# A change to a kernel

A Trainium2 kernel in raw Bass. Each change is traced through the code before it is run; then its result is given, and at the end why.

## The inputs

From the reference program:

~~~python
kernel_name = 'mk_seq_preln_d1_jaxref_r4_4f9719'
~~~

The reference program's inputs, by name, type and shape:

~~~text
L0_attn_x: float32 [8, 512, 256]
L0_attn_Wq: float32 [256, 256]
L0_attn_bq: float32 [256]
L0_attn_Wk: float32 [256, 256]
L0_attn_bk: float32 [256]
L0_attn_Wv: float32 [256, 256]
L0_attn_bv: float32 [256]
L0_attn_Wo: float32 [256, 256]
L0_attn_bo: float32 [256]
L0_ffn_gate_w: float32 [16, 256]
L0_ffn_Wg: float32 [16, 1024, 256]
L0_ffn_Wu: float32 [16, 1024, 256]
L0_ffn_Wd: float32 [16, 256, 1024]
L0_ffn_Sg: float32 [512, 256]
L0_ffn_Su: float32 [512, 256]
L0_ffn_Sd: float32 [256, 512]
~~~

## The kernel

This version passes the check below. Parts that the changes do not touch are left out, as marked.

~~~python
from contextlib import ExitStack
import numpy as np
import concourse.bass as bass
from concourse import mybir
F32 = mybir.dt.float32
F32R = mybir.dt.float32r
BF16 = mybir.dt.bfloat16
I32 = mybir.dt.int32
U32 = mybir.dt.uint32
ALU = mybir.AluOpType
ACT = mybir.ActivationFunctionType
AX = mybir.AxisListType.X
P = 128
B, S, D = 8, 512, 256
T = B * S
NH, DH = 16, 16
WIN = 64
KD = D // P
NT = S // P
E, I, IS = 16, 1024, 512
CAP = T * 2 // E
BITS = 30
PER = BITS // (B - 2)
CT = CAP // P
KI, KS_ = I // P, IS // P
EPS = 1e-5
SCALE = DH ** -0.5
NEG = -1e30
HQ = 4
# ... lines 30 to 36 stand in the diff
LO = [0] + [P * i - WIN for i in range(1, NT)]
HI = [S] + [min(P * i + P + WIN, S) for i in range(1, NT)]
W = [h - l for l, h in zip(LO, HI)]
WZ = [w + 2 for w in W]
SIDE = ZC + 1
FAR = [0, WIN + SIDE, WIN, WIN]
UPPER = [0, SIDE, SIDE, ZC]
def three(h_l, h_r, l_l, l_r):
    return ((h_l, h_r), (h_l, l_r), (l_l, h_r))
def is_peeled(step, n):
    return isinstance(step, int) and step < n
def wait_alone(eng, tally, sem, value):
    eng.wait_ge(sem, value)
    eng.sem_inc(tally[eng.engine], 1)
def build(nc, d):
    with ExitStack() as ctx:
        def sem(name):
# ... lines 54 to 60 stand in the diff
        d["ht"] = scratch("h_t", (B, P, KD, S))
        ident = ctx.enter_context(nc.sbuf_tensor("ident", [P, P], F32))
        bias = ctx.enter_context(nc.sbuf_tensor("bias_qk", [P, 2, KD], F32))
        eps = ctx.enter_context(nc.sbuf_tensor("eps", [P, 1], F32))
# ... lines 65 to 72 stand in the diff
        project(nc, d, sem, tally, ident, bias, eps, ks, qs, v, mask, ident16)
        attend(nc, d, sem, tally, ks, qs, v, mask, ident16)
        att.close()
        mlp(nc, d, sem, tally, ident, eps)
def mlp(nc, d, sem, tally, ident, eps):
    TT = T // P
    with ExitStack() as ctx:
        def sb(name, shape, dt=F32):
            return ctx.enter_context(nc.sbuf_tensor(name, shape, dt))
        group = sb("group", [P, TT, E, CT], BF16)
        wparts = sb("wparts", [P, TT, E, 3], BF16)
        pm = sb("pm", [P, TT, E], BF16)
        probs = sb("probs", [P, NT, B, E])
        seg = sb("seg_probs", [P, S])
        cur = sb("cur", [P, 1], I32)
        blk = sb("blk", [P, P])
        before = sb("before", [P, P])
        lists = ExpertLists(nc, ctx, sem, pm, group, wparts)
        with ExitStack() as early:
            ht_b = early.enter_context(nc.sbuf_tensor("ht_b", [P, 3, 2, KD, S], F32R))
        weights = ExpertWeights(nc, ctx, sem)
# ... lines 94 to 96 left out
def project(nc, d, sem, tally, ident, bias, eps, ks, qs, vs, mask, ident16):
    with ExitStack() as ctx:
        def sb(name, shape, dt=F32):
            return ctx.enter_context(nc.sbuf_tensor(name, shape, dt))
        w32 = sb("wqkv", [P, 3, KD, D])
        w_hi = sb("wqkv_hi", [P, 3, KD, D], F32R)
        w_lo = sb("wqkv_lo", [P, 3, KD, D], F32R)
        bv = sb("bv", [P, D])
        x = sb("x", [P, 2, NT, D])
        xn = sb("xn", [P, 2, NT, D])
# ... lines 107 to 112 left out
        qk = sb("qk", [P, 2, 4, KD, NT, ZC], F32R)
        m32 = sb("mask32", [P, S + WZ[1]])
        ps_t = ctx.enter_context(nc.psum_tensor("ps_t", [P, KD, S], F32))
        ps_qk = ctx.enter_context(nc.psum_tensor("ps_qk", [P, 4, S], F32))
        ps_v = ctx.enter_context(nc.psum_tensor("ps_v", [P, 2, 2, D], F32))
        w_in = sem("p_w_in")
        i_in = sem("p_i_in")
        m_in = sem("p_m_in")
        x_in = [sem("p_x_in0"), sem("p_x_in1")]
        whi = sem("p_whi")
        ready = sem("p_ready")
# ... lines 124 to 133 left out
        qhi_s = sem("p_qhi")
        qlo_s = sem("p_qlo")
        z_s = sem("p_z")
        v_s = sem("p_v")
        vev_s = sem("p_vev")
        out_s = [sem("p_out0"), sem("p_out1")]
        with nc.Block() as block:
            @block.sync
            def _(sp):
                sp.dma_start(x[:, 0], d["x"][0]).then_inc(x_in[0], 16)
                sp.dma_start(ident[:], d["ident"]).then_inc(i_in, 16)
                for n, w in enumerate(("Wq", "Wk", "Wv")):
                    sp.dma_start(w32[:, n], d[w]).then_inc(w_in, 16)
                sp.dma_start(bias[:, 0], d["bq"]).then_inc(w_in, 16)
                sp.dma_start(bias[:, 1], d["bk"]).then_inc(w_in, 16)
                sp.dma_start(bv[:], d["bv"]).then_inc(w_in, 16)
                sp.dma_start(x[:, 1], d["x"][1]).then_inc(x_in[1], 16)
                sp.dma_start(m32[:], d["mask"]).then_inc(m_in, 16)
                def step(i, h, more):
                    b = i * 2 + h
                    if more:
# ... lines 155 to 182 stand in the diff
                    pool.tensor_copy(rows[:, :, :, P], rows[:, :, 0, 0:1].to_broadcast([P, 4 * KD, NT])).then_inc(z_s, 1)
            @block.scalar
            def _(act):
                act.wait_ge(ready, 1)
                def std_of(b):
                    act.wait_ge(mv_s, b * NT + NT)
                    act.activation(std[:], mv[:, :, 1], ACT.Sqrt, bias=eps[:, 0:1]).then_inc(std_s, 1)
                def hi_parts(b, h):
                    act.wait_ge(tr_s, b + 1)
                    act.activation(xt_hi[:, h], ps_t[:], ACT.Copy).then_inc(thi_s, 1)
                def qk_hi(b, h, first):
# ... lines 194 to 200 stand in the diff
                std_of(0)
                act.wait_ge(w_in, 16 * 6)
                act.activation(w_hi[:], w32[:], ACT.Copy).then_inc(whi, 1)
                hi_parts(0, 0)
                def step(b, h, first, more):
                    if more:
                        std_of(b + 1)
                    qk_hi(b, h, first)
                    if more:
                        hi_parts(b + 1, 1 - h)
                step(0, 0, True, True)
                step(1, 1, True, True)
                with act.Fori(1, B // 2 - 1) as i:
                    step(i * 2, 0, False, True)
                    step(i * 2 + 1, 1, False, True)
                step(B - 2, 0, False, True)
                step(B - 1, 1, False, False)
            @block.vector
            def _(dve):
                def norm(i, h, b, first):
# ... lines 221 to 231 left out
                    for t in range(NT):
                        last = dve.tensor_scalar(xn[:, h, t], x[:, h, t], mv[:, t, 0:1], rstd[:, t:t + 1],
                                                 ALU.subtract, ALU.mult)
# ... lines 235 to 239 left out
                def qk_lo(b, h):
                    for n in range(4):
                        w, m = n // 2, n % 2
                        dve.wait_ge(qhi_s, b * 4 + (n + 1))
                        dve.scalar_tensor_tensor(out=qk[:, h, 2 * w + 1, m, :, 0:P], in0=ps_qk[:, n].rearrange("p (k i) -> p k i", i=P),
                                                 scalar=bias[:, w, m:m + 1], in1=qk[:, h, 2 * w, m, :, 0:P].bitcast(F32),
                                                 op0=ALU.add, op1=ALU.subtract).then_inc(qlo_s, 1)
                def v_out(b):
                    for n in range(2):
                        dve.wait_ge(v_s, b * 2 + (n + 1))
                        dve.tensor_tensor(vs[:, bass.ds(b * NT + 2 * n, 2), :], ps_v[:, n],
                                          bv[:].unsqueeze(1).to_broadcast([P, 2, D]), ALU.add).then_inc(vev_s, 1)
# ... lines 252 to 269 left out
            def _(pe):
# ... lines 271 to 278 left out
                def q_and_k(b, h, first):
                    pe.wait_ge(tlo_s, b + 1)
                    for n in range(4):
# ... lines 282 to 284 left out
                        ms = slice(m * P, (m + 1) * P)
# ... lines 286 to 291 left out
                def v(b, h, first):
                    for n in range(2):
                        if not first:
                            pe.wait_ge(vev_s, b * 2 + (n - 1))
                        for j in range(2):
                            t = 2 * n + j
                            ts = slice(t * P, (t + 1) * P)
# ... lines 299 to 301 left out
                                    last = pe.matmul(ps_v[:, n, j], l, r, start=k_n == 0, stop=k_n == 3 * KD - 1)
                                    k_n += 1
                        last.then_inc(v_s, 1)
                pe.wait_ge(i_in, 16)
                transposes(0, 0, True)
                pe.wait_ge(wlo, 1)
                def step(b, h, first, more):
                    q_and_k(b, h, first)
                    if more:
                        transposes(b + 1, 1 - h, False)
                    v(b, h, first)
                step(0, 0, True, True)
                step(1, 1, False, True)
                with pe.Fori(1, B // 2 - 1) as i:
                    step(i * 2, 0, False, True)
                    step(i * 2 + 1, 1, False, True)
                step(B - 2, 0, False, True)
                step(B - 1, 1, False, False)
def attend(nc, d, sem, tally, ks, qs, vs, mask, ident16):
    with ExitStack() as ctx:
# ... lines 322 to 329 stand in the diff
        on = sb("on", [P, 2, S])
        DC = NH * S // P
        den = sb("den", [P, DC])
        ps_s = ctx.enter_context(nc.psum_tensor("ps_s", [P, RING, S], F32))
        ps_p = ctx.enter_context(nc.psum_tensor("ps_p", [P, 2, 2, S], F32))
        ps_o = ctx.enter_context(nc.psum_tensor("ps_o", [P, S], F32))
        qk_in = [sem(f"a_qk_in{s}") for s in range(UB)]
        ones_s = sem("a_ones")
        v_s = sem("a_v")
        m_in = [sem(f"a_m_in{s}") for s in range(UB)]
        sc_s = sem("a_sc")
        mx_s = sem("a_mx")
        neg_s = sem("a_neg")
        mt_s = sem("a_mt")
        st_s = sem("a_st")
# ... lines 345 to 350 stand in the diff
        rden_s = sem("a_rden")
        rden_out = sem("a_rden_out")
        SCORES = [(j, h) for j in range(NT) for h in range(HQ)]
        TJOBS = [(i, p) for i in range(NT) for p in range(HQ // 2)]
# ... lines 355 to 361 stand in the diff
            return tile[:, ZC * n - WIN - 1:ZC * n - WIN - 1 + WZ[n]]
        def tile_of(tile, n):
            return tile[:, ZC * n:ZC * n + P]
        with nc.Block() as block:
            @block.gpsimd
            def _(pool):
                def near_only(u, i):
                    pool.wait_ge(exp_s, u * SJ + 2 * (i + 1))
                    for n in range(W[i] // WIN):
                        first, sign = (n * (WIN + 1), 1) if n < 2 else (UPPER[i] + (n - 2) * (WIN + 1), -1)
                        part = pt[i][:, u % 2, :, first:first + WIN]
                        last = pool.affine_select(out=part, in_=part, pattern=[[0, HQ], [sign, WIN]], compare_op=ALU.is_ge,
                                                  fill=0.0, base=sign * (n % 2) * WIN, channel_multiplier=-sign)
                    last.then_inc(sel_s, 1)
                def take_v(u):
                    b, t = u // UB, u % UB
                    if u >= 2:
                        pool.wait_ge(av_s, u - 1)
# ... lines 380 to 413 stand in the diff
                def load_den(b):
                    for s in range(2):
                        sp.wait_ge(out_s[s], 16 * (UB // 2) * (b + 1))
                    src = d["ot"][b].rearrange("t (h r) (c i) -> t h r c i", r=32, i=DC)[:, :, DH]
                    sp.dma_start(den[:], src).then_inc(den_in, 16)
                def store_rden(b):
                    sp.wait_ge(rden_s, b + 1)
                    sp.dma_start(d["rden"][b].rearrange("h (c i) -> (h c) i", i=DC), den[:]).then_inc(rden_out, 16)
                    sp.wait_ge(rden_out, b * 16 + 16)
                for u in range(UB):
                    load(u)
                m_rows(0)
                for u in range(NU):
                    b, t = u // UB, u % UB
                    if u + 1 < NU:
                        m_rows(u + 1)
                    if u + UB < NU:
                        sp.wait_ge(st_s, (u + 1) * SJ)
                        load(u + UB)
                    if u >= 1:
                        store(u - 1)
                    if b >= 1 and t == 1:
                        load_den(b - 1)
                    if b >= 1 and t == 3:
                        store_rden(b - 1)
                store(NU - 1)
                for h in range(2):
                    sp.wait_ge(out_s[h], 16 * NU // 2)
            @block.vector
            def _(dve):
                def maxima(u):
                    if u >= 2:
                        dve.wait_ge(neg_s, 2 * (u - 1))
                    for g, (j, h) in enumerate(SCORES):
# ... lines 448 to 464 stand in the diff
                for u in range(NU):
                    maxima(u)
                    if u >= 9 and u % UB == 1:
                        reciprocals((u - 9) // UB)
                reciprocals(B - 2)
            @block.scalar
            def _(act):
                def out_rows(u):
                    act.wait_ge(av_s, u + 1)
                    if u >= 2:
                        act.wait_ge(out_s[u % 2], 16 * (u // 2))
                    act.activation(on[:, u % 2], ps_o[:], ACT.Copy).then_inc(nrm_s, 1)
                for u in range(NU):
                    for n, (i, p) in enumerate(TJOBS):
                        act.wait_ge(st_s, u * SJ + n + 1)
                        if n == 0 and u >= 2:
                            act.wait_ge(av_s, u - 1)
                        dst, src = pt[i][:, u % 2, 2 * p:2 * p + 2], ps_p[:, n % 2]
                        if i in (1, 2):
                            dst = dst.rearrange("p r (s c) -> p r s c", s=2)[:, :, :, 0:ZC]
                            src = src[:, :, 0:2 * ZC].rearrange("p r (s c) -> p r s c", s=2)
                        elif i == NT - 1:
                            dst, src = dst[:, :, 0:WZ[i]], src[:, :, 0:WZ[i]]
                        act.activation(dst, src, ACT.Exp, scale=SCALE).then_inc(exp_s, 1)
                        if n == 0 and u >= 2:
                            out_rows(u - 2)
                out_rows(NU - 2)
                out_rows(NU - 1)
            @block.tensor
            def _(pe):
                def score(u, g):
                    b, t = u // UB, u % UB
                    j, h = SCORES[g]
                    n = u * SG + g
                    if g == 0:
# ... lines 500 to 508 stand in the diff
                    pe.matmul(out, q, k, start=True, stop=True).then_inc(sc_s, 1)
                def exponents(u, n):
# ... lines 511 to 517 stand in the diff
                        for r in range(2):
# ... lines 519 to 527 stand in the diff
                        else:
                            last = pe.matmul(out[:, 0:WZ[i]], k, window(q, i), start=True, stop=True)
                    last.then_inc(st_s, 1)
                def near(rows, v, p, i):
                    out = ps_o[rows, LO[i]:HI[i]]
                    if i < NT - 1:
                        pe.matmul(out.rearrange("p (k c) -> p k c", c=WIN), v,
                                  p.rearrange("p (k c) -> p k c", c=WIN + 1)[:, :, 0:WIN],
                                  start=False, stop=True, skip_group_check=True)
                    else:
                        pe.matmul(out[:, 0:WIN], v, p[:, 0:WIN], start=False, stop=True, skip_group_check=True)
                        pe.matmul(out[:, WIN:W[i]], v, p[:, WIN + 1:W[i] + 1], start=False, stop=True, skip_group_check=True)
                def times_v(u, i):
                    s = u % 2
                    if i == 0:
                        pe.wait_ge(exp_s, (u + 1) * SJ)
                        pe.wait_ge(v_s, u + 1)
                        if u >= 1:
                            pe.wait_ge(nrm_s, u)
                    else:
                        pe.wait_ge(sel_s, u * (NT - 1) + i)
                    for h in range(HQ):
                        rows, v = slice(32 * h, 32 * h + 32), vx[:, s, i, h * VW:(h + 1) * VW]
                        if i == 0:
                            pe.matmul(ps_o[rows, 0:N0], v, pt[0][:, s, h, 0:N0], start=True, stop=True, skip_group_check=True)
                        else:
                            near(rows, v, pt[i][:, s, h], i)
                    for h in range(HQ):
                        rows, v = slice(32 * h, 32 * h + 32), vx[:, s, i, h * VW:(h + 1) * VW]
                        if i == 0:
                            last = pe.matmul(ps_o[rows, N0:S], v[0:1], pt[0][0:1, s, h, N0:S], start=False, stop=True,
                                             skip_group_check=True)
                        else:
                            z = FAR[i]
                            last = pe.matmul(ps_o[rows, 0:1], v, pt[i][:, s, h, z:z + 1], start=False, stop=True,
# ... lines 563 to 569 left out
                for u in range(NU):
                    for n in range(SJ):
                        if u + 2 < NU:
# ... lines 573 to 577 left out
                for i in range(NT):
                    times_v(NU - 1, i)
def front(nc, d, sem, tally, ident, eps, group, wparts, pm, probs, seg_probs, cur, blk, before, lists, weights, ht_b):
    SWC = 2 * KD * IS + KS_ * D
# ... lines 582 to 584 left out
    wo32 = weights.w32[:, SWC:SWC + KD * D].rearrange("p (k n) -> p k n", k=KD)
    ga32 = weights.w32[:, SWC + KD * D:SWC + KD * (D + E)].rearrange("p (k n) -> p k n", k=KD)
    DC = NH * S // P
    with ExitStack() as ctx:
        def sb(name, shape, dt=F32):
            return ctx.enter_context(nc.sbuf_tensor(name, shape, dt))
        x1 = sb("x1", [P, T // P, D])
# ... lines 592 to 613 left out
        wo_hi = sb("wo_hi", [P, KD, D], F32R)
        wo_lo = sb("wo_lo", [P, KD, D], F32R)
        ga_hi = sb("ga_hi", [P, KD, E], F32R)
        ga_lo = sb("ga_lo", [P, KD, E], F32R)
        bo = sb("bo", [P, D])
# ... lines 619 to 623 left out
        with ExitStack() as late:
            def sl(name, shape):
                return late.enter_context(nc.sbuf_tensor(name, shape, F32))
            past = sl("past", [P, CT, T // P * E])
# ... lines 628 to 631 left out
            slot1 = sl("slot1", [P, T // P * E])
            jt = sl("jt", [P, T // P * E])
        ot = sb("ot", [P, 2, KD, S])
        rd = sb("rd", [P, KD, S])
        hn = sb("hn", [P, 2, NT, D])
        ot_hi = sb("ot_hi", [P, KD, S], F32R)
        ot_lo = sb("ot_lo", [P, KD, S], F32R)
        ps_gu = ctx.enter_context(nc.psum_tensor("ps_gu", [P, 2, S], F32))
        ps_y = ctx.enter_context(nc.psum_tensor("ps_y", [P, S], F32))
        ps_t = ctx.enter_context(nc.psum_tensor("ps_t3", [P, KD, S], F32))
        ps_w0 = ctx.enter_context(nc.psum_tensor("ps_w", [P, 2, D], F32))
        ps_n = ctx.enter_context(nc.psum_tensor("ps_n", [P, S], F32))
        ps_c = ctx.enter_context(nc.psum_tensor("ps_c", [P, S], F32))
        ps_w = [ps_w0[:], ps_c[:].rearrange("p (j n) -> p j n", j=2)]
        ps_g = ps_n[:, 64:64 + NT * E].rearrange("p (t e) -> p t e", t=NT)
        LIST = slice(16, 16 + lists.COLS)
# ... lines 648 to 684 left out
        out_s = [sem("s_out0"), sem("s_out1")]
# ... lines 686 to 700 left out
        def ht(b, part):
            return ht_b[:, b - 3, part] if 3 <= b < 6 else ht_a[:, b % 3, part]
# ... lines 703 to 705 left out
        def down(w, k):
            o = 2 * KD * IS + k * D
            return w[:, o:o + D]
        def y_bank(b, t):
            return ps_t[:, 0, 0:D] if b >= 2 and t % 2 else ps_y[:, 0:D]
        with nc.Block() as block:
            @block.sync
            def _(sp):
                def load_ot(b):
                    if b >= 2:
                        sp.wait_ge(otlo_s, b - 1)
                    for k in range(KD):
                        for u in range(UB // KD):
                            src = d["ot"][b, k * (UB // KD) + u].rearrange("(h r) q -> h r q", r=32)[:, 0:DH]
                            sp.dma_start(ot[u * HQ * DH:(u + 1) * HQ * DH, b % 2, k], src).then_inc(ot_in[b % 2], 16)
                def load_rd(b):
                    if b >= 1:
                        sp.wait_ge(on_s, b)
                    for k in range(KD):
                        sp.dma_start(rd[:, k], d["rden"][b, k * (NH // KD):(k + 1) * (NH // KD), :].unsqueeze(1)
                                     .to_broadcast([NH // KD, DH, S])).then_inc(rd_in, 16)
# ... lines 727 to 736 left out
                den_rows = d["ot"][B - 1].rearrange("t (h r) (c i) -> t h r c i", r=32, i=DC)[:, :, DH]
# ... lines 738 to 758 left out
                def store(b):
                    sp.wait_ge(yev_s, b * NT + NT)
                    sp.dma_start(d["out"].rearrange("(b t p) n -> b p t n", t=NT, p=P)[b],
                                 x1[:, b * NT:(b + 1) * NT]).then_inc(out_s[b % 2], 16)
# ... lines 763 to 769 left out
                for h in range(2):
                    sp.wait_ge(out_s[h], 16 * (B // 2))
            @block.gpsimd
            def _(pool):
                def parts(b):
                    pool.wait_ge(othi_s, b + 1)
                    pool.tensor_tensor(ot_lo[:], ot[:, b % 2], ot_hi[:].bitcast(F32), ALU.subtract).then_inc(otlo_s, 1)
                def biased(b):
                    pool.wait_ge(x_in[b], 16)
                    xs = x1[:, b * NT:(b + 1) * NT]
                    pool.tensor_tensor(xs, xs, bo[:].unsqueeze(1).to_broadcast([P, NT, D]), ALU.add).then_inc(xb_s, 1)
# ... lines 781 to 786 left out
                for dst, src in ((wo32, "Wo"), (ga32, "gate"), (bo[:], "bo")):
                    pool.dma_start(dst, d[src]).then_inc(w_in, 16)
                for dst, src in ((sw32, "Sw"), (blk[:], "blk"), (before[:], "before")):
                    pool.dma_start(dst, d[src]).then_inc(sw_in, 16)
                pool.wait_ge(w_in, 48)
                parts(0)
                biased(0)
                parts(1)
# ... lines 795 to 797 left out
                parts(2)
                biased(2)
                biased(3)
                parts(3)
                low(0)
                low(1)
                parts(4)
# ... lines 805 to 807 left out
                parts(5)
# ... lines 809 to 811 left out
                parts(6)
                biased(7)
                low(5)
                parts(7)
# ... lines 816 to 835 left out
            def _(act):
                def ot_part(b):
# ... lines 838 to 840 left out
                    act.activation(ot_hi[:], ot[:, b % 2], ACT.Copy).then_inc(othi_s, 1)
# ... lines 842 to 844 left out
                def ht_part(b):
# ... lines 846 to 851 left out
                    act.activation(ht(b, 0), ps_t[:], ACT.Copy).then_inc(hthi_s, 1)
# ... lines 853 to 857 left out
                def high(g):
# ... lines 859 to 861 left out
                    act.activation(h_hi[:, g % HC], h32[:, g % 2], ACT.Copy).then_inc(hhi_s, 1)
                act.wait_ge(w_in, 48)
                act.activation(wo_hi[:], wo32, ACT.Copy).then_inc(whi, 1)
                act.activation(ga_hi[:], ga32, ACT.Copy).then_inc(whi, 1)
# ... lines 866 to 868 left out
                act.activation(sw_hi[:], sw32, ACT.Copy).then_inc(swhi, 1)
# ... lines 870 to 919 left out
            def _(dve):
                def divide(b):
                    dve.wait_ge(ot_in[b % 2], (b // 2 + 1) * 64)
                    dve.wait_ge(rd_in, (b + 1) * 32)
                    dve.tensor_tensor(ot[:, b % 2], ot[:, b % 2], rd[:], ALU.mult).then_inc(on_s, 1)
# ... lines 925 to 930 left out
                def norm(b):
# ... lines 932 to 944 left out
                    for t in range(NT):
                        last = dve.tensor_scalar(hn[:, b % 2, t], x1[:, b * NT + t, :], mv[:, t, 0:1], rstd[:, t:t + 1],
                                                 ALU.subtract, ALU.mult)
# ... lines 948 to 954 left out
                def h_of(g):
# ... lines 956 to 959 left out
                    dve.tensor_tensor(h32[:, g % 2], ge[:, g % 2], ps_gu[:, 1], ALU.mult).then_inc(h_s, 1)
# ... lines 961 to 970 left out
                def soften():
# ... lines 972 to 974 left out
                    dve.tensor_tensor(gl[:].rearrange(flat), logits[:].rearrange(flat),
                                      gmax[:].unsqueeze(2).to_broadcast(wide), ALU.subtract).then_inc(soft_s, 1)
                def share():
# ... lines 978 to 982 left out
                    dve.tensor_tensor(probs[:].rearrange(flat), gl[:].rearrange(flat),
                                      gr[:].unsqueeze(2).to_broadcast(wide), ALU.mult).then_inc(soft_s, 1)
# ... lines 985 to 1000 left out
                def update(n):
                    dve.wait_ge(tot_s, n + 1)
                    dve.tensor_scalar(hit[:], ps_c[:, 0:1], float(CAP), bits_f[:, n:n + 1], ALU.is_ge,
                                      ALU.mult).then_inc(hit_s, 1)
# ... lines 1005 to 1028 left out
                def choose_equal():
                    dve.wait_ge(seg_n_s, 2)
                    done(dve.tensor_scalar(need[:], ps_n[:, 0:1], -1.0, float(CAP), ALU.mult, ALU.add))
                    done(dve.tensor_scalar(need[:], need[:], ps_n[:, 1:2], None, ALU.subtract))
                    done(dve.scalar_tensor_tensor(out=equal[:], in0=run[:], scalar=need[:, 0:1], in1=equal[:],
                                                  op0=ALU.is_le, op1=ALU.mult))
# ... lines 1035 to 1039 left out
                def number_all():
                    dve.wait_ge(seg_n_s, 3)
                    done(dve.scalar_tensor_tensor(out=run[:], in0=run[:], scalar=ps_n[:, 2:3], in1=above[:],
                                                  op0=ALU.add, op1=ALU.mult))
# ... lines 1044 to 1053 left out
                def slot_row():
                    done(dve.tensor_scalar(past[:, 0], jt[:], -float(P), -1.0, ALU.mult, ALU.add))
                    done(dve.tensor_tensor(pm[:].rearrange("p t e -> p (t e)"), slot1[:], past[:, 0], ALU.add))
                def slot_group():
                    spread = [P, T // P * E, CT]
                    done(dve.tensor_tensor(group[:].rearrange("p t e g -> p (t e) g"), jt[:].unsqueeze(2).to_broadcast(spread),
                                           lists.iota32[:, 0:CT].unsqueeze(1).to_broadcast(spread), ALU.is_equal))
# ... lines 1061 to 1179 left out
            def _(pe):
                def wo(b):
                    pe.wait_ge(otlo_s, b + 1)
                    for n in range(2):
                        if b >= 1:
                            pe.wait_ge(x1_s, b * 2 + (n - 1))
                        for j in range(2):
                            ts = slice((2 * n + j) * P, (2 * n + j + 1) * P)
# ... lines 1188 to 1201 left out
                def route(b):
# ... lines 1203 to 1205 left out
                    for t in range(NT):
                        ts = slice(t * P, (t + 1) * P)
# ... lines 1208 to 1236 left out
                def down_tile(b, t):
# ... lines 1238 to 1241 left out
                    ts = slice(t * P, (t + 1) * P)
# ... lines 1243 to 1374 left out
class ExpertLists:
# ... lines 1376 to 1378 left out
    TILES = T // P
    def __init__(self, nc, stack, sem, pm, group, wparts):
        def sb(name, shape, dt=F32):
            return stack.enter_context(nc.sbuf_tensor(name, shape, dt))
# ... lines 1383 to 1393 left out
        self.xg = sb("xg", [P, CT, D])
# ... lines 1395 to 1404 left out
    def make_rhs(self, dve, e):
        for g in range(CT):
            sel = self.group[:, :, e, g].unsqueeze(2)
            dve.tensor_tensor(self.rhs[:, :, g, 0:2], self.ids[:], sel.to_broadcast([P, self.TILES, 2]), ALU.mult)
            last = dve.tensor_tensor(self.rhs[:, :, g, 2:5], self.wparts[:, :, e, :],
                                     sel.to_broadcast([P, self.TILES, 3]), ALU.mult)
        last.then_inc(self.rhs_s, 1)
    def make_hot(self, dve, e, c):
        n = self.TILES // self.PARTS
        ts = slice(c * n, (c + 1) * n)
        dve.tensor_tensor(self.hot[:, ts], self.pm[:, ts, e:e + 1].to_broadcast([P, n, P]),
                          self.iota[:].unsqueeze(1).to_broadcast([P, n, P]), ALU.is_equal).then_inc(self.hot_s, 1)
# ... lines 1417 to 1423 left out
    def take(self, dve, e, s, bank):
# ... lines 1425 to 1427 left out
        dve.scalar_tensor_tensor(out=self.idx[:, s], in0=self.lst[:, :, 0], scalar=float(P), in1=self.lst[:, :, 1],
                                 op0=ALU.mult, op1=ALU.add).then_inc(self.idx_s, 1)
# ... lines 1430 to 1432 left out
    def gather(self, pool, tally, rows, e, s, tiles=range(CT)):
        wait_alone(pool, tally, self.idx_s, e + 1)
        for c in tiles:
            pool.indirect_dma_start(self.xg[:, c], None, rows, bass.IndirectOffsetOnAxis(ap=self.idx[:, s, c:c + 1], axis=0)
                                    ).then_inc(self.xg_in, 16)
class ExpertWeights:
    COLS = 3 * KD * I
    STEP = COLS // KI
    def __init__(self, nc, stack, sem):
        self.w32 = stack.enter_context(nc.sbuf_tensor("w32", [P, self.COLS], F32))
# ... lines 1443 to 1445 left out
    def place_parts(self, nc, stack):
        self.hi = stack.enter_context(nc.sbuf_tensor("w_hi", [P, 2, self.COLS], F32R))
        self.lo = stack.enter_context(nc.sbuf_tensor("w_lo", [P, 2, self.COLS], F32R))
    def load(self, sp, d, e, n):
        cs = slice(n * KD * I, (n + 1) * KD * I)
        sp.dma_start(self.w32[:, cs], d["We"][e, :, cs]).then_inc(self.in_s[n], 16)
    def hi_part(self, act, e, s, m):
        for n in range(m * self.STEP // (KD * I), (m * self.STEP + self.STEP - 1) // (KD * I) + 1):
            act.wait_ge(self.in_s[n], e * 16 + 16)
        cs = slice(m * self.STEP, (m + 1) * self.STEP)
        act.activation(self.hi[:, s, cs], self.w32[:, cs], ACT.Copy).then_inc(self.hi_s, 1)
    def lo_part(self, eng, e, s, m):
        eng.wait_ge(self.hi_s, e * KI + (m + 1))
        cs = slice(m * self.STEP, (m + 1) * self.STEP)
        eng.tensor_tensor(self.lo[:, s, cs], self.w32[:, cs], self.hi[:, s, cs].bitcast(F32),
                          ALU.subtract).then_inc(self.lo_s, 1)
def experts(nc, d, sem, tally, ident, lists, weights):
    w_hi, w_lo, wlo_s = weights.hi, weights.lo, weights.lo_s
    with ExitStack() as ctx:
        def sb(name, shape, dt=F32):
            return ctx.enter_context(nc.sbuf_tensor(name, shape, dt))
# ... lines 1467 to 1469 left out
        def down(w, s, k):
            o = 2 * KD * I + k * D
            return w[:, s, o:o + D]
# ... lines 1473 to 1481 left out
        ys = sb("ys", [P, 2, CT, D])
        ps_gu = ctx.enter_context(nc.psum_tensor("ps_gu6", [P, 2, 2, CAP], F32))
        ps_y = ctx.enter_context(nc.psum_tensor("ps_y6", [P, 2, S], F32))
        ps_t = ctx.enter_context(nc.psum_tensor("ps_t6", [P, KD, CAP], F32))
# ... lines 1486 to 1498 left out
        with nc.Block() as block:
# ... lines 1500 to 1524 left out
            def _(act):
                def x_hi(e):
                    act.wait_ge(tr_s, e + 1)
                    for k in range(KD):
                        act.activation(xt_hi[:, k], ps_t[:, k], ACT.Copy).then_inc(xhi_s, 1)
# ... lines 1530 to 1532 left out
                for e in range(E):
                    s, more = e % 2, e + 1 < E
                    for m in range(KI):
# ... lines 1536 to 1544 left out
                        act.activation(h_hi[:, m], h32[:, (e * KI + m) % HB], ACT.Copy).then_inc(hhi_s, 1)
# ... lines 1546 to 1548 left out
                    for c in range(CT):
# ... lines 1550 to 1554 left out
                        act.activation(ys[:, s, c], ps_y[:, c % 2, 0:D], ACT.Copy,
                                       scale=wt[:, e % SLOTS, c:c + 1]).then_inc(ys_s, 1)
            @block.vector
            def _(dve):
# ... lines 1559 to 1573 left out
                for e in range(E):
                    s, more = e % 2, e + 1 < E
                    for m in range(KI):
# ... lines 1577 to 1579 left out
                        dve.tensor_tensor(h32[:, (e * KI + m) % HB], ge[:, m % 2], ps_gu[:, m % 2, 1], ALU.mult).then_inc(h_s, 1)
# ... lines 1581 to 1592 left out
            def _(pe):
# ... lines 1594 to 1600 left out
                for e in range(E):
# ... lines 1602 to 1620 left out
                    def contract(t, ks):
                        ts = slice(t * P, (t + 1) * P)
                        for k in ks:
# ... lines 1624 to 1626 left out
                            for l, r in three(h_hi[:, k, ts], down(w_hi, s, k), h_lo[:, k, ts], down(w_lo, s, k)):
                                last = pe.matmul(ps_y[:, t % 2, 0:D], l, r, start=c == 0, stop=c == 3 * KI - 1)
# ... lines 1629 to 1633 left out
                    contract(1, range(KI - 1))
                    contract(0, range(KI - 1, KI)).then_inc(y_s, 1)
                    contract(1, range(KI - 1, KI)).then_inc(y_s, 1)
                    for t in range(2, CT):
                        pe.wait_ge(ys_s, e * CT + (t - 1))
                        contract(t, range(KI)).then_inc(y_s, 1)
_OUT = ((B, S, D), "float32")
def _mask():
    p = np.arange(P)[:, None]
    c = np.arange(S)[None]
    near = np.abs(p - c) <= WIN
    first = np.where(near | (p == 0) | (c == 0), 0.0, NEG)
    z = np.arange(WZ[1])[None]
    far = z % ZC == WIN
    c = z - (z > WIN) - (z > WIN + ZC)
    rest = np.where(far | ((c >= p) & (c <= p + 2 * WIN)), 0.0, NEG)
    return np.concatenate([first, rest], 1).astype(np.float32)
def _layouts(a):
    def rows(w):
        return np.ascontiguousarray(w.reshape(-1, P, w.shape[-1]).transpose(1, 0, 2))
    def rows_e(w):
# ... lines 1655 to 1664 stand in the diff
    out["Sw"] = np.concatenate([rows(g[n].T).reshape(P, -1) for n in ("Sg", "Su", "Sd")], 1)
    out["We"] = np.concatenate([rows_e(g[n].transpose(0, 2, 1)).reshape(E, P, -1) for n in ("Wg", "Wu", "Wd")], 2)
    out["mask"] = _mask()
    out["ident"] = np.eye(P, dtype=np.float32)
    p = np.arange(P)
    same = p[:, None] % E == p[None] % E
    out["blk"] = same.astype(np.float32)
    out["before"] = (same & (p[:, None] < p[None])).astype(np.float32)
    bits = [2.0 ** (BITS - 1 - n) for n in range(BITS)] + [0.0]
    out["bits"] = np.ascontiguousarray(np.broadcast_to(np.array(bits, np.float32), (P, len(bits))))
    out["iota"] = np.ascontiguousarray(np.broadcast_to(p.astype(np.float32), (P, P)))
    tiles = np.arange(T // P).reshape(B, NT).T.reshape(-1)
    ids = np.stack(np.broadcast_arrays(tiles[None], p[:, None]), -1)
    out["ids"] = np.ascontiguousarray(ids.astype(np.float32))
    return out
def program(nc, arrays):
    d = {}
    for name, a in arrays.items():
        d[name] = nc.dram_tensor(f"in_{name}", a.shape, F32, kind="ExternalInput").ap()
    d["out"] = nc.dram_tensor("out", (T, D), F32, kind="ExternalOutput").ap()
    build(nc, d)
def kernel(**inputs):
# ... lines 1687 to 1692 left out
    return r.results[0]["out"].reshape(B, S, D)
~~~

## The check

Each version is built for the chip and then run in the instruction-level simulator with its race detector on. The run must end, and the outputs must be finite and agree with the reference within bounds. A version can fail by a data race, a semaphore race, a deadlock, NaN or inf, wrong values, a read of memory that it has not written, or a refusal by the build. The simulator fills memory that was never written with NaN and refuses most reads of bytes that still belong to an earlier tile.

## Change 1, to the kernel above

~~~diff
--- before.py
+++ after.py
@@ -30,7 +30,7 @@
 UB = NH // HQ
 NU = B * UB
 VW = 32
-M_ROW = 48
+M_ROW = 96
 RING = 3
 ZC = P + 1
 ZS = NT * ZC
@@ -54,7 +54,7 @@
             return ctx.enter_context(nc.semaphore(name))
         def scratch(name, shape):
             return nc.dram_tensor(name, shape, F32).ap()
-        d["qk"] = scratch("qk_parts", (B, 4, D, ZS))
+        d["qk"] = scratch("qk_parts", (B, UB, 4, DH, HQ, ZS))
         d["ot"] = scratch("attn_t", (B, UB, P, S))
         d["rden"] = scratch("rden", (B, NH, S))
         d["hn"] = scratch("h_rows", (T, D))
@@ -65,8 +65,8 @@
         tally = {nc.vector.engine: sem("tally_dve"), nc.gpsimd.engine: sem("tally_pool"),
                  nc.sync.engine: sem("tally_sp")}
         att = ctx.enter_context(ExitStack())
-        ks = att.enter_context(nc.sbuf_tensor("ks", [P, UB, HQ // 2, ZS], F32R))
-        qs = att.enter_context(nc.sbuf_tensor("qs", [P, UB, HQ // 2, ZS], F32R))
+        ks = att.enter_context(nc.sbuf_tensor("ks", [P, UB, HQ, ZS], F32R))
+        qs = att.enter_context(nc.sbuf_tensor("qs", [P, UB, HQ, ZS], F32R))
         v = att.enter_context(nc.sbuf_tensor("v", [P, B * NT, D], F32))
         mask = att.enter_context(nc.sbuf_tensor("mask16", [P, S + WZ[1]], BF16))
         ident16 = att.enter_context(nc.sbuf_tensor("ident16", [P, P], BF16))
@@ -155,28 +155,32 @@
                         sp.wait_ge(xn_s, b + 1)
                         sp.dma_start(x[:, h], d["x"][b + 2]).then_inc(x_in[h], 16)
                     sp.wait_ge(z_s, b + 1)
-                    sp.dma_start(d["qk"][b].rearrange("c (m p) q -> p c m q", p=P),
-                                 qk[:, h].rearrange("p c m k i -> p c m (k i)").bitcast(F32)).then_inc(out_s[h], 16)
+                    for c in range(4):
+                        for m in range(KD):
+                            dst = d["qk"][b, m * UB // KD:(m + 1) * UB // KD, c].rearrange("t d h q -> t (d h) q")
+                            sp.dma_start(dst, qk[:, h, c, m].rearrange("p k i -> p (k i)").bitcast(F32)).then_inc(out_s[h], 16)
                 with sp.Fori(0, B // 2 - 1) as i:
                     step(i, 0, True)
                     step(i, 1, True)
                 step(B // 2 - 1, 0, False)
                 step(B // 2 - 1, 1, False)
                 for h in range(2):
-                    sp.wait_ge(out_s[h], 16 * (B // 2))
+                    sp.wait_ge(out_s[h], 128 * (B // 2))
             @block.gpsimd
             def _(pool):
                 pool.memset(eps[:], EPS).then_inc(ready, 1)
                 pool.wait_ge(ready, 1)
                 pool.memset(qs[:].bitcast(F32), 0.0).then_inc(ready, 1)
                 pool.wait_ge(ready, 2)
-                pool.memset(ks[:].bitcast(F32), 1.0).then_inc(ready, 1)
+                pool.memset(ks[:].bitcast(F32), 0.0).then_inc(ready, 1)
                 pool.wait_ge(ready, 3)
+                pool.memset(ks[M_ROW:M_ROW + 2].bitcast(F32), 1.0).then_inc(ready, 1)
+                pool.wait_ge(ready, 4)
                 pool.wait_ge(m_in, 16)
                 pool.tensor_copy(mask[:], m32[:]).then_inc(ready, 1)
                 pool.wait_ge(i_in, 16)
                 pool.tensor_copy(ident16[:], ident[:]).then_inc(ready, 1)
-                pool.wait_ge(ready, 5)
+                pool.wait_ge(ready, 6)
                 for b in range(B):
                     pool.wait_ge(qlo_s, b * 4 + 4)
                     rows = qk[:, b % 2].rearrange("p c m k i -> p (c m) k i")
@@ -194,7 +198,7 @@
                     for n in range(4):
                         act.wait_ge(qk_s, b * 4 + (n + 1))
                         if n == 0 and not first:
-                            act.wait_ge(out_s[h], b * 8 - 8 * h)
+                            act.wait_ge(out_s[h], (b * 8 - 8 * h) * 8)
                         w, m = n // 2, n % 2
                         act.activation(qk[:, h, 2 * w, m, :, 0:P], ps_qk[:, n].rearrange("p (k i) -> p k i", i=P), ACT.Identity,
                                        bias=bias[:, w, m:m + 1]).then_inc(qhi_s, 1)
@@ -322,8 +326,8 @@
         def sb(name, shape, dt=F32):
             return ctx.enter_context(nc.sbuf_tensor(name, shape, dt))
         vx = sb("vx", [P, 2, NT, HQ * VW])
-        mx = sb("mx", [P, 2, 2, 2, NT])
-        nm = sb("nm", [P, 2, 2, 2 * NT], F32R)
+        mx = sb("mx", [P, 2, HQ, NT])
+        nm = sb("nm", [P, 2, HQ * NT], F32R)
         mt = sb("mt", [P, 2, 32])
         junk = sb("junk_s", [P, RING, S], BF16)
         pt = [sb(f"pt{i}", [P, 2, HQ, S if i == 0 else 2 * SIDE]) for i in range(NT)]
@@ -345,6 +349,7 @@
         exp_s = sem("a_exp")
         av_s = sem("a_av")
         sel_s = sem("a_sel")
+        far_s = sem("a_far")
         nrm_s = sem("a_nrm")
         out_s = [sem("a_out0"), sem("a_out1")]
         den_in = sem("a_den_in")
@@ -355,7 +360,7 @@
         SG, SJ = len(SCORES), len(TJOBS)
         N0 = P + WIN
         MK = P // 32
-        LOADS, MROWS = 12, 2 * MK + 4
+        LOADS, MROWS = 4, 2
         def whole(tile):
             return tile.rearrange("p (k c) -> p k c", c=ZC)[:, :, 0:P]
         def window(tile, n):
@@ -380,34 +385,36 @@
                     src = vs[:, b * NT:(b + 1) * NT, t * HQ * DH:(t + 1) * HQ * DH].rearrange("p n (h c) -> p n h c", c=DH)
                     dst = vx[:, u % 2].rearrange("p n (h c) -> p n h c", c=VW)[:, :, :, 0:DH]
                     pool.tensor_copy(dst, src).then_inc(v_s, 1)
+                def far_rows(u):
+                    t = u % UB
+                    pool.wait_ge(m_in[t], (u // UB + 1) * 16 * MROWS)
+                    rows = qs[M_ROW:M_ROW + 2, t]
+                    pool.tensor_copy(rows.rearrange("c h (j i) -> c h j i", j=NT)[:, :, 1:3, P],
+                                     rows[:, :, 0:1].to_broadcast([2, HQ, 2])).then_inc(far_s, 1)
                 pool.memset(vx[:], 1.0).then_inc(ones_s, 1)
                 pool.wait_ge(ones_s, 1)
+                far_rows(0)
                 for u in range(NU):
                     take_v(u)
-                    for i in range(1, NT):
-                        near_only(u, i)
+                    near_only(u, 1)
+                    if u + 1 < NU:
+                        far_rows(u + 1)
+                    near_only(u, 2)
+                    near_only(u, 3)
             @block.sync
             def _(sp):
                 def load(u):
                     b, t = u // UB, u % UB
-                    for dst, parts in ((qs, (0, 0, 1)), (ks, (2, 3, 2))):
-                        for n, part in enumerate(parts):
-                            heads = d["qk"][b, part, t * HQ * DH:(t + 1) * HQ * DH, :].rearrange(
-                                "(p r c) q -> r c p q", r=2, c=DH)
-                            for r in range(2):
-                                row = 64 * r + DH * n
-                                sp.dma_start(dst[row:row + DH, t].bitcast(F32), heads[r]).then_inc(qk_in[t], 16)
+                    for dst, row, part, n in ((qs, 0, 0, 1), (qs, DH, 0, 2), (ks, 0, 2, 2), (ks, 2 * DH, 2, 1)):
+                        sp.dma_start(dst[row:row + n * DH, t].bitcast(F32),
+                                     d["qk"][b, t, part:part + n].rearrange("c d h q -> (c d) h q")).then_inc(qk_in[t], 16)
                 def m_rows(u):
                     t = u % UB
                     sp.wait_ge(mt_s, u + 1)
-                    for r in range(2):
-                        rows = qs[64 * r + M_ROW:64 * r + M_ROW + 2, t].bitcast(F32)
-                        for k in range(MK):
-                            dst = rows.rearrange("c p (j i) -> c (p j) i", j=NT)[:, :, 32 * k:32 * k + 32]
-                            sp.dma_start(dst, mt[32 * k + 16 * r:32 * k + 16 * r + 16, u % 2]).then_inc(m_in[t], 16)
-                        for z in (1, 2):
-                            sp.dma_start(rows[:, :, ZC * z + P:ZC * (z + 1)], mt[16 * r:16 * r + 16:NT, u % 2, 0:1],
-                                         allow_slow_non_contiguous=True).then_inc(m_in[t], 16)
+                    for c in range(2):
+                        dst = qs[M_ROW + c, t].rearrange("h (j i) -> (h j) i", j=NT)[:, 0:P].rearrange("m (k i) -> m k i", k=MK)
+                        src = mt[:, u % 2].rearrange("(k c m) i -> c m k i", k=MK, c=2)[c]
+                        sp.dma_start(dst.bitcast(F32), src).then_inc(m_in[t], 16)
                 def store(u):
                     sp.wait_ge(nrm_s, u + 1)
                     sp.dma_start(d["ot"][u // UB, u % UB], on[:, u % 2]).then_inc(out_s[u % 2], 16)
@@ -448,17 +455,17 @@
                         dve.wait_ge(sc_s, u * SG + g + 1)
                         n, m = (S, mask[:, 0:S]) if j == 0 else (WZ[j], mask[:, S:S + WZ[j]])
                         dve.tensor_tensor_reduce(junk[:, (u * SG + g) % RING, 0:n], ps_s[:, (u * SG + g) % RING, 0:n], m, 1.0, -3e38, ALU.add, ALU.max,
-                                                 mx[:, u % 2, h % 2, h // 2, j:j + 1]).then_inc(mx_s, 1)
+                                                 mx[:, u % 2, h, j:j + 1]).then_inc(mx_s, 1)
                     dve.wait_ge(mx_s, (u + 1) * SG)
-                    m = mx[:, u % 2].rearrange("p r h j -> p r (h j)")
-                    dve.tensor_scalar(nm[:, :, 0], m, -1.0, None, ALU.mult).then_inc(neg_s, 1)
+                    m = mx[:, u % 2].rearrange("p h j -> p (h j)")
+                    dve.tensor_scalar(nm[:, 0], m, -1.0, None, ALU.mult).then_inc(neg_s, 1)
                     dve.wait_ge(neg_s, 2 * u + 1)
-                    dve.scalar_tensor_tensor(out=nm[:, :, 1], in0=m, scalar=-1.0, in1=nm[:, :, 0].bitcast(F32),
+                    dve.scalar_tensor_tensor(out=nm[:, 1], in0=m, scalar=-1.0, in1=nm[:, 0].bitcast(F32),
                                              op0=ALU.mult, op1=ALU.subtract).then_inc(neg_s, 1)
                     dve.wait_ge(neg_s, 2 * u + 2)
                     if u >= 2:
                         dve.wait_ge(m_in[(u - 2) % UB], ((u - 2) // UB + 1) * 16 * MROWS)
-                    dve.transpose(mt[:, u % 2], nm[:].rearrange("p r c m -> p (r c m)").bitcast(F32)).then_inc(mt_s, 1)
+                    dve.transpose(mt[:, u % 2], nm[:].rearrange("p c m -> p (c m)").bitcast(F32)).then_inc(mt_s, 1)
                 def reciprocals(b):
                     dve.wait_ge(den_in, b * 16 + 16)
                     dve.reciprocal(den[:], den[:]).then_inc(rden_s, 1)
@@ -500,9 +507,8 @@
                         pe.wait_ge(qk_in[t], (b + 1) * 16 * LOADS)
                     if n >= RING:
                         pe.wait_ge(mx_s, n + 1 - RING)
-                    rows = slice(64 * (h % 2), 64 * (h % 2) + M_ROW)
-                    q = tile_of(qs[rows, t, h // 2], j)
-                    k = ks[rows, t, h // 2]
+                    q = tile_of(qs[0:M_ROW, t, h], j)
+                    k = ks[0:M_ROW, t, h]
                     k = whole(k) if j == 0 else window(k, j)
                     out = ps_s[:, n % RING]
                     out = out.rearrange("p (k c) -> p k c", c=P) if j == 0 else out[:, 0:WZ[j]]
@@ -511,7 +517,7 @@
                     b, t = u // UB, u % UB
                     i, p = TJOBS[n]
                     if n == 0:
-                        pe.wait_ge(m_in[t], (b + 1) * 16 * MROWS)
+                        pe.wait_ge(far_s, u + 1)
                     if u * SJ + n >= 2:
                         pe.wait_ge(exp_s, u * SJ + n - 1)
                     if i == 0:
@@ -519,9 +525,8 @@
                             pe.matmul(ps_p[:, n % 2, r, 0:N0], ident16[:], mask[:, 0:N0], start=True, stop=False,
                                       skip_group_check=True)
                     for r in range(2):
-                        rows = slice(64 * r, 64 * r + 64)
-                        k = tile_of(ks[rows, t, p], i)
-                        q, out = qs[rows, t, p], ps_p[:, n % 2, r]
+                        k = tile_of(ks[:, t, 2 * p + r], i)
+                        q, out = qs[:, t, 2 * p + r], ps_p[:, n % 2, r]
                         if i == 0:
                             last = pe.matmul(out.rearrange("p (k c) -> p k c", c=P), k, whole(q), start=False,
                                              stop=True, skip_group_check=True)
@@ -1655,10 +1660,14 @@
         return np.ascontiguousarray(w.reshape(w.shape[0], -1, P, w.shape[-1]).transpose(0, 2, 1, 3))
     g = {k.split("_", 2)[-1]: np.asarray(v) for k, v in a.items()}
     out = {"x": np.ascontiguousarray(g["x"].reshape(B, NT, P, D).transpose(0, 2, 1, 3))}
-    for n in ("Wq", "Wk", "Wv", "Wo"):
+    def by_step(w):
+        return np.ascontiguousarray(w.reshape(-1, UB, HQ, DH).transpose(0, 1, 3, 2).reshape(w.shape))
+    for n in ("Wv", "Wo"):
         out[n] = rows(g[n])
+    for n in ("Wq", "Wk"):
+        out[n] = rows(by_step(g[n]))
     for n in ("bq", "bk"):
-        out[n] = np.ascontiguousarray(g[n].reshape(KD, P).T)
+        out[n] = np.ascontiguousarray(by_step(g[n]).reshape(KD, P).T)
     for n in ("bv", "bo"):
         out[n] = np.ascontiguousarray(np.broadcast_to(g[n], (P, D)))
     out["gate"] = rows(g["gate_w"].T)
~~~

### Trace

1. Hunks in order.
 - `M_ROW` goes 48 to 96.
 - Scratch `qk` becomes (B, UB, 4, DH, HQ, ZS).
 - `ks`, `qs` become [P, 4, 4, 516].
 - The projection store becomes eight DMAs per sample; `out_s` counts scale by 8.
 - Pool zeroes `ks`, sets two rows to 1.0, and waits `ready` 6.
 - `mx`, `nm` are reshaped; `far_s` is new.
 - `LOADS, MROWS = 4, 2`.
 - `far_rows` is added on Pool; `load` and `m_rows` are rewritten.
 - `maxima`, `score` and `exponents` use the new indices, and `exponents` waits on `far_s`.
 - `by_step` permutes the columns of Wq, Wk and the biases.

2. Space. Each of `ks`, `qs` goes from 16512 to 33024 bytes per partition. With `v` 32768, the mask, identities and small tiles, that is about 101 KB. The printed projection tiles add about 72 KB, of which `qk` is 33024. The sum is about 173 KB; unseen lines 107 to 112 hold more, so no exact total can be formed. The Trainium skill gives about 208 KiB usable, leaving some 40 KB for them. In `attend` the printed tiles add about 53 KB. No excess shows.

3. Column order. `by_step` maps head t*4+h, element d to column t*64+d*4+h. With m = column // 128, t is 2m or 2m+1. The store slice `m * UB // KD:(m + 1) * UB // KD` is 0:2 and 2:4. Partition p = (t%2)*64+d*4+h meets the `"t d h q -> t (d h) q"` order: 2*64 rows against 128. Biases get the same permutation. V and Wo keep the old order, and `take_v` reads V that way. Consistent.

4. Loads. Part c is `2 * w` high, `2 * w + 1` low: 0 and 1 for q, 2 and 3 for k. `qs` rows 0:16 hold part 0, 16:48 parts 0 and 1; `ks` rows 0:32 hold parts 2 and 3, 32:48 part 2. The products are hi·hi, hi·lo, lo·hi, as intended. `(c d)` merges because the c step is 16 times the d step. Four DMAs match LOADS: 64 on the first visit, 512 on the last.

5. Do unwritten rows reach the contraction? `qs` is memset whole to 0, `ks` whole to 0, then `ks[M_ROW:M_ROW + 2]` to 1.0. Scores read rows 0:96, of which 48:96 are zero on both sides. Exponents read 128 rows; only 96 and 97 add the maximum parts. The increments of `ready` are eps 1, qs 2, ks 3, rows 4, mask 5, ident16 6, and the last wait is 6. Waits at 2, 3 and 4 order the Pool cores. Partition 96 starts a quadrant.

6. Projection counts. One sample gives 8*16 = 128 on `out_s[h]`. The Scalar wait `(b * 8 - 8 * h) * 8` is 128 for b=2,h=0 and b=3,h=1; for b=7,h=1 it is 384, after three prior samples. The end wait is 128*4 = 512. Every wait asks for full totals, so partial DMA increments cannot satisfy it early.

7. Maxima. `mx[:, u % 2, h, j:j + 1]` gives m = h*4+j. `nm[:, 0]` and `nm[:, 1]` are 16 wide, 32 columns in all. The Vector transpose works in 32×32 blocks, so `mt[32k + 16c + m, i] = nm[32k + i, c, m]`. The `neg_s` waits order high, low and transpose.

8. `m_rows`. The destination is `qs[M_ROW + c, t]` seen as (h j), then k i: 16 by 4 by 32 in one partition. Source `"(k c m) i -> c m k i"` has matching shape, and value (m, k, i) is the maximum for query 32k+i of tile j. The flat order is right.
 A serious question: source dim k steps 32 partitions behind leading dim m. The Trainium skill's DMA page says such a pattern builds and runs, but that trn2 takes partitions from dim 0 only and lands in other bytes of the row. If that reading is modelled, k=1 starts 32*256 = 8192 bytes past `mt`, inside tiles such as `pt0`, unwritten at u=0. If the pattern is walked flat, the values are exact. The integer-indexed destination raises the same question. The check is the simulator; the skill does not say which reading it uses. The point stays open as the main risk.

9. `far_rows`. It waits `m_in[t]` at 32 per visit, the full two DMAs, then copies column 0 of each head into column P of j=1,2. The old two small DMAs carried the same value, `mt` at j=0, i=0. Shapes are [2,4,2] on both sides; Pool touches SBUF only. The copied columns are disjoint from those `m_rows` writes. `exponents` waits `far_s` at u+1, which implies `m_in`.

10. Reuse. Could `m_rows(u+4)` overwrite rows still read by exponents of u? It is issued in SP iteration u+3, after `sp.wait_ge(st_s, ...)` in earlier iterations. The last such wait, at u=27, is 28*8 and covers every remaining reuse. Far copies follow those DMAs. Scores stop at row 95, so the new maxima never overlap score reads, which is what raising M_ROW buys. `mt` is rewritten only after `m_in` for u-2.

11. Deadlock. Pool runs near(u,1), far(u+1), near(u,2), near(u,3). Far(u+1) needs `m_rows(u+1)`, first in SP iteration u. The preceding store(u-2) needs out_rows(u-2), hence exp(u,0), hence far(u), already issued. Scores of u+1 are ahead: the PE loop carries an `if u + 2 < NU` branch, its body left out. At SP u=7, `store_rden(0)` waits for reciprocals after maxima(9); `m_rows(8)` precedes it and load(9) was issued at u=5. At the end, `m_rows(31)` is issued at u=30 and far_rows(31) in Pool trip 30. No cycle appears in the printed lines.

12. PE operands. Both matmul forms now start at row 0 with 96 or 128 rows, so the two row tiles are gone and no new row-tile collision is possible. Output banks `ps_s`, `ps_p` and their waits are unchanged.

13. Weighing. Layout, counts, initialisation and ordering all hold. The riskiest new access is the `mt` source of `m_rows`: its ordering is closed by `sp.wait_ge(mt_s, u + 1)` and its values by the transpose order, but only on a flat reading of partitions. On the chip's reading it would fetch other tiles' unwritten bytes first. With flat interpretation in the simulator, a pass is the likelier outcome, at moderate confidence.

Verdict before the run: it passes the check (chance of passing: 60 in 100).

### Result

The version was refused by the build.

~~~text
AssertionError: Cannot rearrange SBTensorHandle or PSumTensorHandle across different partitions
  line 74, in build: attend(nc, d, sem, tally, ks, qs, v, mask, ident16)
  line 404, in attend: @block.sync
  line 432, in _: m_rows(0)
  line 415, in m_rows: dst = qs[M_ROW + c, t].rearrange("h (j i) -> (h j) i", j=NT)[:, 0:P].rearrange("m (k i) -> m k i", k=MK)
~~~

## Trying a fix

The build refuses a `rearrange` in `m_rows` that regroups the leading dimension of an on-chip tensor. `qs[M_ROW + c, t]` drops the partition dimension, so `h` leads and `"h (j i) -> (h j) i"` merges it. Step 8 doubted this access but expected it to build. The next line has the same slip: `"(k c m) i -> c m k i"` splits the 128 partitions of `mt`. Mending the destination alone leaves that line. The repair tried here takes two whole destination partitions and unsplit source ranges. Rows 32k to 32k+31 of `mt` hold c, then m, by 32 queries, so each k is one DMA of 32 by 32 values into 2 by 16 by 32. That makes MK = 4 DMAs, so `MROWS` must be `MK`.

~~~diff
--- before.py
+++ after.py
@@ -361,5 +361,5 @@
         N0 = P + WIN
         MK = P // 32
-        LOADS, MROWS = 4, 2
+        LOADS, MROWS = 4, MK
         def whole(tile):
             return tile.rearrange("p (k c) -> p k c", c=ZC)[:, :, 0:P]
@@ -412,8 +412,7 @@
                     t = u % UB
                     sp.wait_ge(mt_s, u + 1)
-                    for c in range(2):
-                        dst = qs[M_ROW + c, t].rearrange("h (j i) -> (h j) i", j=NT)[:, 0:P].rearrange("m (k i) -> m k i", k=MK)
-                        src = mt[:, u % 2].rearrange("(k c m) i -> c m k i", k=MK, c=2)[c]
-                        sp.dma_start(dst.bitcast(F32), src).then_inc(m_in[t], 16)
+                    rows = qs[M_ROW:M_ROW + 2, t].bitcast(F32).rearrange("c h (j i) -> c (h j) i", j=NT)
+                    for k in range(MK):
+                        sp.dma_start(rows[:, :, 32 * k:32 * k + 32], mt[32 * k:32 * k + 32, u % 2]).then_inc(m_in[t], 16)
                 def store(u):
                     sp.wait_ge(nrm_s, u + 1)
~~~

The partition dimension now stays first on both sides, in the form the original kernel used with 2 by 8 by 32 against 16 by 32. Each visit adds 64 to `m_in[t]`, which `far_rows` and `maxima` both take from `MROWS`. Order and space do not change. The remaining risk is a fault that the refusal hid in the Vector, Scalar or Tensor blocks, such as the 96-row score matmul. A pass is likely. Chance of passing: 79 in 100.

The patched version failed with a data race.

~~~text
RaceCondition: Serialization hazard (Pool instruction with Q7 core 0 reading SBUF partitions 96-111 then Pool instruction with Q7 core 6 reading SBUF partitions 96-111): the earlier instruction is Pool instruction #20 and engine Pool is only synchronized with Pool instructions through #19 when the current instruction issues; two Q7 cores both reading, or both writing, the same 16 SBUF partitions at the same time can corrupt data and hang the Pool engine (seen on trn2 hardware). Make the Pool engine wait for the earlier instruction's completion before it issues the current one.
Earlier instruction:
I-1057 :  PL TensorCopy wait:S[a_m_in0]>=64 out=[dt.float32r@qs_set+792833:[[8256, 2], [516, 4], [129, 2]]] in=[dt.float32r@qs_set+792576:[[8256, 2], [516, 4], [0, 2]]]  update:S[a_far]++1
Current instruction:
[cut]
~~~

### A second try, on top of the first

The first fault is gone: the build passed, and a race that the refusal hid now shows. The earlier instruction, Pool #20, waits `a_m_in0` for 64 and raises `a_far`, so it is the copy of `far_rows(0)`. It starts at partition 96, so Q7 core 0 serves partitions 96 to 111. The current instruction is cut; by program order it is likely the copy of `take_v(0)`, whose 128 partitions put core 6 there. Pool is synchronized only through #19. Change 1 set this off by adding `far_rows` without a wait on its completion. The other side has the same slip: `near_only(u, 1)` runs on all partitions just before `far_rows(u + 1)`. Both waits belong in `far_rows`: `sel_s` at 3(u-1)+1 before the copy, `far_s` at u+1 after it.

~~~diff
--- before.py
+++ after.py
@@ -388,8 +388,11 @@
                 def far_rows(u):
                     t = u % UB
+                    if u >= 1:
+                        pool.wait_ge(sel_s, (u - 1) * (NT - 1) + 1)
                     pool.wait_ge(m_in[t], (u // UB + 1) * 16 * MROWS)
                     rows = qs[M_ROW:M_ROW + 2, t]
                     pool.tensor_copy(rows.rearrange("c h (j i) -> c h j i", j=NT)[:, :, 1:3, P],
                                      rows[:, :, 0:1].to_broadcast([2, HQ, 2])).then_inc(far_s, 1)
+                    pool.wait_ge(far_s, u + 1)
                 pool.memset(vx[:], 1.0).then_inc(ones_s, 1)
                 pool.wait_ge(ones_s, 1)
~~~

Every `far_rows` copy now starts after the preceding Pool instruction completes and ends before the next one issues; at u=0 the wait on `ones_s` covers the start. In the projection the waits on `ready` at 3 and 4 already enclose the two-row memset. Both new waits count increments that Pool has already issued, so they add no cycle. Values or a later race in the new layout remain unproved, but the ordering of the reused rows holds, so a pass is likely. Chance of passing: 82 in 100.

The patched version passed the check.

The run confirms the two mends together for the check; the patched version was not run on a chip. The patch cures both faults: partitions stay whole, and Pool completes each `far_rows` copy before its next instruction. It orders each `far_rows` copy with the Pool instructions on both sides of it and uses four DMAs per visit for the intended two. The `sel_s` wait was not tested alone, so the run does not prove that it is needed. The first try placed the remaining risk in the Vector, Scalar or Tensor blocks; the fault that showed lay in the Pool block.

## Why change 1 failed

The first rule comes from the message: a `rearrange` of an SBUF tensor may not work across partitions. The failing line holds two rearranges; likely the first is refused, since the second leaves its leading `m` whole. Before the change, the slice `64 * r + M_ROW:64 * r + M_ROW + 2` kept the partition dim in front, and plain or stepped slices cut `mt`.

The second rule comes from the race message: two Pool instructions in which different Q7 cores both read, or both write, the same 16 SBUF partitions need a wait between them. Cores are counted from the operand's start partition, so an operand that starts at partition 96 shifts the numbering. Before the change, every Pool instruction in `attend` covered all 128 partitions, which gave each core the same partitions throughout.

On a chip. The build refuses this version, so no program exists and nothing reaches a chip.

The trace in hindsight. Step 8 went wrong first. It found the place, then treated it only as a question of a flat walk or the chip's reading, and so assumed that both views could be constructed. "The flat order is right" judged only the values. The diff gave a sign: its removed lines kept a two-partition slice with `"c p (j i) -> c (p j) i"`, and only the new lines dropped the partition dim before regrouping.

Step 9 missed the second fault. It checked shapes, the DMA wait and that "Pool touches SBUF only", but not which cores serve `qs[M_ROW:M_ROW + 2, t]`. Step 5 had the means: it names the waits that order the Pool cores around the two-row memset, which starts at the same partition. Step 13's claim that ordering holds is therefore false.

The counts in steps 6, 7 and 10 recount correctly. Step 10's clause that the separation of scores and maxima "is what raising M_ROW buys" is false, without effect on the result: the old score slice also stopped at `64 * (h % 2) + M_ROW`, just below the maxima. Step 9's "old two small DMAs" is a miscount without effect on the result: the removed loops issue four per visit, two for each `r`.

To carry over. When DMAs are merged by a rearranged view of an SBUF tile, check that the partition dim stays as the leading dim and is neither split nor folded, nor dropped by an integer index before a `rearrange` that regroups the dim then in front.
